# Two-layer decoder with several attention kinds and mixture-of-experts feed-forward stages

A Trainium2 kernel in raw Bass, and a series of changes to it. Each change is traced through the code, then its result is given.

The kernel runs seven stages, A to G, over four batches in three loops: A, B, C and the front of D, then the relative-position attention of D, then the rest of D with E, F and G. Each engine has its own instruction stream in one block. Weights stay in SBUF tiles that the sync queue loads once, while many stage buffers are cut from one shared `arena`. Between the first and second loops the stage D operands travel through DRAM tensors such as `q_s` and `k_s`, and `sp_D` loads them again for each turn and stores `y1` and `y2`. Ordering between engines comes from semaphores, whose wait targets inside the loops grow by a fixed count per turn, and `Chain` makes the Vector engine wait on its own results.

## The inputs

The reference program's inputs, by name, type and shape:

~~~text
x: float32 [4, 512, 128]
ctx_1024: float32 [4, 154, 128]
mask_SxS2_bk1: bool [512, 154]
mask_BxS2_bf0: bool [4, 154]
L0_attn_W_q: float32 [128, 128]
L0_attn_b_q: float32 [128]
L0_attn_W_k: float32 [128, 128]
L0_attn_b_k: float32 [128]
L0_attn_W_v: float32 [128, 128]
L0_attn_b_v: float32 [128]
L0_attn_W_o: float32 [128, 128]
L0_attn_b_o: float32 [128]
L0_xattn_Wq: float32 [128, 128]
L0_xattn_bq: float32 [128]
L0_xattn_Wk: float32 [128, 128]
L0_xattn_bk: float32 [128]
L0_xattn_Wv: float32 [128, 128]
L0_xattn_bv: float32 [128]
L0_xattn_Wo: float32 [128, 128]
L0_xattn_bo: float32 [128]
L0_ffn_Wg: float32 [8, 128]
L0_ffn_W1: float32 [8, 128, 512]
L0_ffn_b1: float32 [8, 512]
L0_ffn_W2: float32 [8, 512, 128]
L0_ffn_b2: float32 [8, 128]
L1_attn_Wq: float32 [128, 128]
L1_attn_bq: float32 [128]
L1_attn_Wk: float32 [128, 128]
L1_attn_bk: float32 [128]
L1_attn_Wv: float32 [128, 128]
L1_attn_bv: float32 [128]
L1_attn_Wo: float32 [128, 128]
L1_attn_bo: float32 [128]
L1_attn_rel_k: float32 [257, 8]
L1_attn_rel_v: float32 [257, 8]
L1_xattn_Wq: float32 [128, 128]
L1_xattn_bq: float32 [128]
L1_xattn_Wk: float32 [128, 128]
L1_xattn_bk: float32 [128]
L1_xattn_Wv: float32 [128, 128]
L1_xattn_bv: float32 [128]
L1_xattn_Wo: float32 [128, 128]
L1_xattn_bo: float32 [128]
L1_ffn_g1: float32 [128]
L1_ffn_g2: float32 [128]
L1_ffn_wq: float32 [128, 1024]
L1_ffn_wk: float32 [128, 256]
L1_ffn_wv: float32 [128, 256]
L1_ffn_wo: float32 [1024, 128]
L1_ffn_router_w: float32 [128, 8]
L1_ffn_router_b: float32 [8]
L1_ffn_w1: float32 [8, 128, 256]
L1_ffn_w2: float32 [8, 128, 256]
L1_ffn_w3: float32 [8, 256, 128]
~~~

## The kernel

This version passes the check below. Parts that the changes do not touch are left out, as marked.

~~~python
from contextlib import ExitStack
import concourse.bass as bass
from concourse import mybir
ALU = mybir.AluOpType
ACT = mybir.ActivationFunctionType
AX = mybir.AxisListType
F32 = mybir.dt.float32
BF16 = mybir.dt.bfloat16
P = 128
B = 4
S = 512
NT = S // P
H = 16
DK = P // H
KS = 154
KP = 160
REP = 4
HALF = H // 2 * KP
NCH = HALF // P
NPER = KP // 32
VW = P + H
MASKED = -1e30
LN_EPS = 1e-5
ATT_EPS = 1e-6
RMS_EPS = 1e-6
E1, HID1 = 8, 512
E2, HID2 = 8, 256
CAP = B * S // 8
HQ, HKV, KD = 16, 4, 64
NG = HQ // HKV
NU = S // DK
RELW = NU - 1 + S
RVS = S - P + S
SOFT = 1.0 / DK ** 0.5
COLB = ["A_bq", "B_bq", "B_bk", "D_bq", "D_bk", "E_bq", "E_bk"]
ROWB = ["A_bk", "A_bv", "A_bo", "B_bv", "B_bo", "D_bv", "D_bo", "E_bv", "E_bo", "F_g1", "F_g2", "G_rb", "rank", "index"]
SQW = ["A_q", "A_k", "A_v", "A_o", "B_q", "B_k", "B_v", "B_o", "D_q", "D_k", "D_v", "D_o", "E_q", "E_k", "E_v", "E_o"]
SQC = ["ident", "block", "mask_i", "tri", "ones"]
class Chain:
    def __init__(self, eng, sem, per_turn):
        self.eng, self.sem, self.per_turn = eng, sem, per_turn
    def turn(self, index):
        self.base, self.n = index * self.per_turn, 0
    def __call__(self, ins):
        self.n += 1
        ins.then_inc(self.sem, 1)
        self.eng.wait_ge(self.sem, self.base + self.n)
    def end(self):
        assert self.n == self.per_turn, (self.n, self.per_turn)
def decoder(nc, t, out, last="G"):
    stages = "ABCDEFG"[: "ABCDEFG".index(last) + 1]
    NX3 = len(stages) - 4
    ctx = ExitStack()
    with ctx:
        def sb(name, shape, dt=F32):
            return ctx.enter_context(nc.sbuf_tensor(name, shape, dt))
        def sem(name):
            return ctx.enter_context(nc.semaphore(name))
        ps = ctx.enter_context(nc.psum_tensor("ps", [P, 8, 512], F32))
        sqw = sb("sqw", [P, len(SQW), P])
        w = {n: sqw[:, i, :] for i, n in enumerate(SQW)}
        sqc = sb("sqc", [P, len(SQC), P])
        c = {n: sqc[:, i, :] for i, n in enumerate(SQC)}
        colb = sb("colb", [P, len(COLB) + E1 * HID1 // P])
        rowb = sb("rowb", [P, len(ROWB), P])
        row = {n: rowb[:, i, :] for i, n in enumerate(ROWB)}
        identb = sb("identb", [P, P], BF16)
        causal = sb("causal", [P, P], BF16)
        dec_row = sb("dec_row", [P, S])
        dec_col = sb("dec_col", [P, NT])
        vmask = sb("vmask", [P, NPER, P + 96])
        rmask = sb("rmask", [P, P + 64])
        xmask = sb("xmask", [P, NT, REP * KP], BF16)
        amask = sb("amask", [P, NT, KP], BF16)
        kmask = sb("kmask", [P, B, KP], BF16)
        rk = sb("rk", [P, RELW])
        rv = sb("rv", [P, RVS * DK])
        cwg = sb("cwg", [P, E1])
        cw1 = sb("cw1", [P, E1, HID1])
# ... lines 80 to 101 left out
        tmp = sb("tmp", [P, S])
        ctxT = sb("ctxT", [P, 2, KP])
        onehot = sb("onehot", [P, NT, P])
        ohsum = sb("ohsum", [P, 2 * E2])
        ARENA = 11296
        arena = sb("arena", [P, ARENA])
        used = [0]
        def cut(n):
            used[0] += n
            assert used[0] <= ARENA, used[0]
            return arena[:, used[0] - n:used[0]]
        amask_in, kmask_in = (cut(NT * KS).bitcast(mybir.dt.int32).rearrange("p (t k) -> p t k", k=KS) for _ in range(2))
        s_const = sem("s_const")
        s_prep = sem("s_prep")
        s_zero = sem("s_zero")
        SH = [{n: sem(f"s_{n}{i}") for n in ("x", "ctx", "xn", "var", "root", "tr", "xT", "ch", "wo")} for i in range(2)]
        s_xout = sem("s_xout")
        s_store = sem("s_store")
        NLN = (4, NX3)
        NNORM = (4, [0, 1, 3, 4][NX3])
        NWO = (2, 1 + (NX3 > 0))
        DH = dict(A=(0, 0), B=(0, 1), C=(0, 2), D=(0, 3), E=(1, 0), F=(1, 1), G=(1, 2))
        s_aq, s_akv, s_aqr, s_akvr, s_akvp, s_abd, s_aout, s_aao = map(sem, (
            "s_aq", "s_akv", "s_aqr", "s_akvr", "s_akvp", "s_abd", "s_aout", "s_aao"))
        XA = {}
# ... lines 127 to 129 left out
        NXH = 2 * NT
        def arena_A():
            used[0] = 0
            return dict(qf=cut(S), kf=cut(S), v1=cut(NT * 2 * P), bd=cut(2 * P), den=cut(S))
        TA = arena_A()
        def pe_transpose(pe, b, k, src=xn):
            ph, g = DH[k]
            s = SH[ph]
            pe.wait_ge(s["xn"], b * (NLN[ph] * NT) + (g + 1) * NT)
            for i in range(NT):
                ins = nc.tensor.transpose(ps[:, 0, i * P:(i + 1) * P], src[:, i, :], c["ident"])
            ins.then_inc(s["tr"], 1)
            pe.wait_ge(s["xT"], b * NLN[ph] + g + 1)
        def act_transpose(act, b, k):
            ph, g = DH[k]
            act.wait_ge(SH[ph]["tr"], b * NLN[ph] + g + 1)
            nc.scalar.copy(xnT[:, :], ps[:, 0, :]).then_inc(SH[ph]["xT"], 1)
        def dve_norm(dve, ch, b, k, keep=None):
            ph, g = DH[k]
            s = SH[ph]
# ... lines 150 to 155 left out
            ch(ins)
            nc.vector.tensor_scalar(var[:, :], mv[:, :, 1], LN_EPS, None, ALU.add).then_inc(s["var"], 1)
            dve.wait_ge(s["root"], b * NNORM[ph] + g + 1)
            ch(nc.vector.reciprocal(rstd[:, :], root[:, :]))
            for i in range(NT):
                ins = nc.vector.tensor_scalar(xn[:, i, :], x[:, i, :], mv[:, i, 0:1], rstd[:, i:i + 1],
                                        ALU.subtract, ALU.mult)
                if keep is None:
                    ins.then_inc(s["xn"], 1)
            if keep is not None:
                keep(ins)
        def act_root(act, b, k, second=0):
            ph, g = DH[k]
            g += second + (k == "G")
            act.wait_ge(SH[ph]["var"], b * NNORM[ph] + g + 1)
            nc.scalar.activation(root[:, :], var[:, :], ACT.Sqrt).then_inc(SH[ph]["root"], 1)
        def pe_project(pe, b, ph, g, wo):
            for i in range(NT):
                ins = nc.tensor.matmul(ps[:, 7, i * P:(i + 1) * P], aoT[:, i * P:(i + 1) * P], wo,
                                       start=True, stop=True)
            ins.then_inc(SH[ph]["wo"], 1)
        def dve_residual(dve, ch, b, ph, g, bo):
            dve.wait_ge(SH[ph]["wo"], b * NWO[ph] + g + 1)
            ch(nc.vector.tensor_tensor(tmp[:, :].rearrange("p (a n) -> p a n", a=NT),
                                       ps[:, 7, :].rearrange("p (a n) -> p a n", a=NT),
                                       bo.unsqueeze(1).to_broadcast([P, NT, P]), ALU.add))
            ch(nc.vector.tensor_tensor(x[:, :, :], x[:, :, :],
                                       tmp[:, :].rearrange("p (a n) -> p a n", a=NT), ALU.add))
        def pe_A(pe, b):
            pe_transpose(pe, b, "A")
            nc.tensor.matmul(ps[:, 1, :], w["A_q"], xnT[:, :], start=True, stop=True).then_inc(s_aq, 1)
            for i in range(NT):
                o = ps[:, 2 + i // 2, (i % 2) * 256:(i % 2) * 256 + 256]
                nc.tensor.matmul(o, xnT[:, i * P:(i + 1) * P], sqw[:, 1:3, :].rearrange("p a n -> p (a n)"),
                                 start=True, stop=True).then_inc(s_akv, 1)
            pe.wait_ge(s_akvr, b * NT + NT)
            for i in range(NT):
                ins = nc.tensor.matmul(ps[:, 4, 0:256], TA["kf"][:, i * P:(i + 1) * P],
                                       TA["v1"][:, i * 256:(i + 1) * 256], start=(i == 0), stop=(i == NT - 1))
            ins.then_inc(s_akvp, 1)
            pe.wait_ge(s_abd, b * 2 + 2)
            for j in range(2):
                nc.tensor.matmul(ps[:, 5 + j, :], TA["bd"][:, j * P:(j + 1) * P], TA["qf"],
                                 start=True, stop=True).then_inc(s_aout, 1)
            pe.wait_ge(s_aao, b + 1)
            pe_project(pe, b, 0, 0, w["A_o"])
        def act_A(act, b):
            act_root(act, b, "A")
            act_transpose(act, b, "A")
            act.wait_ge(s_aq, b + 1)
            nc.scalar.activation(q_t[:, :], ps[:, 1, :], ACT.Relu, bias=colb[:, 0:1]).then_inc(s_aqr, 1)
        def dve_A(dve, ch, b):
            dve_norm(dve, ch, b, "A")
            v1 = TA["v1"].rearrange("p (a n) -> p a n", a=NT)
            for i in range(NT):
# ... lines 211 to 215 left out
                nc.vector.tensor_scalar(TA["kf"][:, i * P:(i + 1) * P], tmp[:, i * P:(i + 1) * P], 0.0,
                                        dec_col[:, i:i + 1], ALU.max, ALU.mult).then_inc(s_akvr, 1)
            dve.wait_ge(s_aqr, b + 1)
            nc.vector.tensor_tensor(TA["qf"], q_t[:, :], dec_row[:, :], ALU.mult).then_inc(s_abd, 1)
            dve.wait_ge(s_akvp, b + 1)
            nc.vector.tensor_tensor(TA["bd"].rearrange("p (a n) -> p a n", a=2),
                                    ps[:, 4, 0:256].rearrange("p (a n) -> p a n", a=2),
                                    c["block"].unsqueeze(1).to_broadcast([P, 2, P]), ALU.mult).then_inc(s_abd, 1)
            dve.wait_ge(s_aout, b * 2 + 2)
            ch(nc.vector.tensor_scalar(TA["den"], ps[:, 6, :], ATT_EPS, None, ALU.add))
# ... lines 226 to 229 left out
        TX = dict(kt=cut(KP), kbd=cut(H * KP), vs=cut(2 * NCH * VW), d0=cut(HALF), d1=cut(HALF),
# ... lines 231 to 234 left out
        def pe_X(pe, b, k):
            s = XA[k]
            pe.wait_ge(SH[DH[k][0]]["ctx"], b * 32 + 32)
            flat = ctxT[:, :, :].rearrange("p a n -> p (a n)")
            nc.tensor.matmul(ps[:, 1, 0:KP], w[k + "_k"], flat[:, 0:KP], start=True, stop=True).then_inc(s["kv"], 1)
            for j in range(NPER):
                o = ps[:, 2 + j // 4, (j % 4) * P:(j % 4 + 1) * P]
                ins = nc.tensor.matmul(o, flat[:, j * P % KP:j * P % KP + P], w[k + "_v"], start=True, stop=True)
            ins.then_inc(s["kv"], 1)
            pe_transpose(pe, b, k)
            nc.tensor.matmul(ps[:, 4, :], w[k + "_q"], xnT[:, :], start=True, stop=True).then_inc(s["qp"], 1)
            mask = bmask if k == "B" else xmask
            pe.wait_ge(s["kbd"], b + 1)
            pe.wait_ge(s["vs"], b + 1)
            pe.wait_ge(s["qt"], b + 1)
            if k == "B":
                pe.wait_ge(s["mask"], b + 1)
            def scores(n):
                i, half, bank = n // 2, n % 2, 3 * (n % 2)
                if n >= 2:
                    pe.wait_ge(s["o"], b * NXH + n - 1)
                for j in range(3):
                    at, width = j * 512, min(512, HALF - j * 512)
                    nc.tensor.matmul(ps[:, bank + j, 0:width], q_t[:, i * P:(i + 1) * P],
                                     TX["kbd"][:, half * HALF + at:half * HALF + at + width], start=True, stop=False)
                    ins = nc.tensor.matmul(ps[:, bank + j, 0:width], identb[:, :],
                                           mask[:, i, at % KP:at % KP + width], start=False, stop=True)
                ins.then_inc(s["sc"], 1)
            scores(0)
            for n in range(NXH):
                if n + 1 < NXH:
                    scores(n + 1)
                half, bank = n % 2, 3 * (n % 2)
                d = TX["d%d" % (n % 2)]
                pe.wait_ge(s["exp"], b * NXH + n + 1)
                rounds = [(0, 4), (4, 8), (8, NCH)]
                for r, (c0, c1) in enumerate(rounds):
                    m = 3 * n + r
                    if m >= 2:
                        pe.wait_ge(s["ptc"], b * 3 * NXH + m - 1)
                    for cc in range(c0, c1):
                        ins = nc.tensor.transpose(ps[:, 6 + m % 2, (cc - c0) * P:(cc - c0 + 1) * P],
                                                  d[:, cc * P:(cc + 1) * P], c["ident"])
                    ins.then_inc(s["pt"], 1)
                for r, (c0, c1) in enumerate(rounds):
                    pe.wait_ge(s["ptc"], b * 3 * NXH + 3 * n + r + 1)
                    for cc in range(c0, c1):
                        ins = nc.tensor.matmul(ps[:, bank + 2, 256:256 + VW], TX["pt"][:, cc * P:(cc + 1) * P],
                                               vs[:, half * NCH + cc, :], start=(cc == 0), stop=(cc == NCH - 1))
                ins.then_inc(s["pv"], 1)
            pe.wait_ge(s["o"], b * NXH + NXH)
            for i in range(NT):
                ins = nc.tensor.transpose(ps[:, 0, i * P:(i + 1) * P], TX["ao"][:, i * P:(i + 1) * P], c["ident"])
            ins.then_inc(s["aT"], 1)
            pe.wait_ge(s["aTc"], b + 1)
            pe_project(pe, b, DH[k][0], 1, w[k + "_o"])
        def act_X(act, b, k):
            s = XA[k]
            qb, kb = COLB.index(k + "_bq"), COLB.index(k + "_bk")
            act.wait_ge(s["kv"], b * 2 + 1)
            nc.scalar.activation(TX["kt"], ps[:, 1, 0:KP], ACT.Identity, bias=colb[:, kb:kb + 1]).then_inc(s["kt"], 1)
            act_root(act, b, k)
            act_transpose(act, b, k)
            act.wait_ge(s["qp"], b + 1)
            nc.scalar.activation(q_t[:, :], ps[:, 4, :], ACT.Identity, bias=colb[:, qb:qb + 1]).then_inc(s["qt"], 1)
            scale = SOFT if k == "B" else 1.0 / KS ** 0.5
            def copies(n):
# ... lines 302 to 316 left out
        def dve_X(dve, ch, b, k):
# ... lines 318 to 329 left out
            def shift(n):
# ... lines 331 to 337 left out
                nc.vector.tensor_tensor(TX["d%d" % (n % 2)].rearrange("p (h k) -> p h k", h=8), sc,
                                        m.unsqueeze(2).to_broadcast([P, 8, KP]), ALU.subtract).then_inc(s["sub"], 1)
                gg = TX["g"][:, 8 * (n % 2):8 * (n % 2) + 8]
                rr = TX["r"][:, 8 * (n % 2):8 * (n % 2) + 8]
# ... lines 342 to 378 left out
        def bc(a, *shape):
            return a.to_broadcast([P, *shape])
        gt = {n: sb("gt_" + n, [P, NT, E1]) for n in ("logit", "eq", "oh1", "oh2", "sel", "pos", "junk")}
        gs = {n: sb("gs_" + n, [P, NT]) for n in ("m1", "m2", "top", "e2", "s1", "s2", "t1", "t2", "a1", "a2", "cy", "cz")}
        def dve_first(ch, logits, best, oh, done=None):
            ch(nc.vector.tensor_reduce(best[:, :], logits, AX.X, ALU.max))
            ch(nc.vector.tensor_tensor(gt["eq"][:, :, :], logits, bc(best[:, :].unsqueeze(2), NT, E1), ALU.is_ge))
# ... lines 386 to 389 left out
        SC = {n: sem("s_c_" + n) for n in ("gate", "oh", "ohT", "ohTc", "b2", "h", "hs", "y", "acc")}
        used[0] = 0
        TC = dict(h0=cut(4 * S), h1=cut(4 * S), ohT=cut(S))
# ... lines 393 to 428 left out
        def act_C(act, b):
            act_root(act, b, "C")
            act_transpose(act, b, "C")
            for e in range(E1):
# ... lines 433 to 437 left out
                for j in range(NC1):
                    m = e * NC1 + j
                    act.wait_ge(SC["h"], b * E1 * NC1 + m + 1)
                    nc.scalar.activation(TC["h%d" % (e % 2)][:, j * S:(j + 1) * S], ps[:, 4 + m % 2, :], ACT.Gelu,
                                         bias=colb[:, len(COLB) + m:len(COLB) + m + 1]).then_inc(SC["hs"], 1)
        def dve_C(dve, ch, b):
            dve_norm(dve, ch, b, "C")
# ... lines 445 to 457 left out
        SD = {n: sem("s_d_" + n) for n in ("kp", "kt", "qt", "v", "spill", "ld", "a", "sc", "max", "exp", "t", "ptc", "pv",
                                           "y", "yst", "ch", "ao", "at")}
        used[0] = 0
        TD = dict(kt=cut(S), v=cut(S), qi=cut(H * NU), nmax=cut(NU), rsum=cut(NU), y1=cut(S), y2=cut(S), ao2=cut(S),
# ... lines 462 to 464 left out
        q_s, k_s, v_s, x_s, y1_s, y2_s = (nc.dram_tensor(n, (B, P, S), F32, kind="Internal").ap()
                                          for n in ("q_s", "k_s", "v_s", "x_s", "y1_s", "y2_s"))
        def turns_D(eng, body):
            for u in (0, 1):
                body(u, u, u)
            with eng.Fori(1, NU // 2 - 1) as v:
                for s in (0, 1):
                    body(2 * v + s, s, 2)
            for s in (0, 1):
                body(NU - 2 + s, s, 2)
# ... lines 475 to 482 left out
        def act_D0(act, b):
            act_root(act, b, "D")
            act_transpose(act, b, "D")
            kb = COLB.index("D_bk")
            act.wait_ge(SD["kp"], b * 3 + 2)
            nc.scalar.activation(TD["kt"], ps[:, 5, :], ACT.Identity, bias=colb[:, kb:kb + 1]).then_inc(SD["kt"], 1)
        def dve_D0(dve, ch, b):
            dve_norm(dve, ch, b, "D")
            qb = COLB.index("D_bq")
            dve.wait_ge(SD["kp"], b * 3 + 1)
            nc.vector.tensor_scalar(q_t[:, :], ps[:, 4, :], colb[:, qb:qb + 1], SOFT, ALU.add, ALU.mult)\
                .then_inc(SD["qt"], 1)
            dve.wait_ge(SD["kp"], b * 3 + 3)
# ... lines 496 to 498 left out
        def sp_D0(sp, b):
            one = lambda a: a[bass.ds(b, 1)].rearrange("o p n -> p (o n)")
            sp.wait_ge(SD["qt"], b + 1)
            sp.dma_start(one(q_s), q_t[:, :]).then_inc(SD["spill"], 16)
            sp.dma_start(one(x_s), x[:, :, :].rearrange("p i n -> p (i n)")).then_inc(SD["spill"], 16)
            sp.wait_ge(SD["kt"], b + 1)
            sp.dma_start(one(k_s), TD["kt"]).then_inc(SD["spill"], 16)
            sp.wait_ge(SD["v"], b + 1)
            sp.dma_start(one(v_s), TD["v"]).then_inc(SD["spill"], 16)
            sp.wait_ge(SD["spill"], b * 64 + 64)
        LD = 16 * (3 + DK)
        def sp_D(sp, b):
            sp.wait_ge(SD["y"], b * NU)
            one = lambda a: a[bass.ds(b, 1)].rearrange("o p n -> p (o n)")
            sp.dma_start(q_t[:, :], one(q_s)).then_inc(SD["ld"], 16)
            sp.dma_start(TD["kt"], one(k_s)).then_inc(SD["ld"], 16)
            sp.dma_start(TD["v"], one(v_s)).then_inc(SD["ld"], 16)
            other = q_s.rearrange("c p q -> (c p) q").rearrange("(h b d) q -> b d h q", b=B, d=DK)
            for i in range(DK):
                sp.dma_start(TD["qi"][i * DK:(i + 1) * DK, :].rearrange("d (h u) -> d h u", h=H),
                             other[bass.ds(b, 1), :, :, i * NU:(i + 1) * NU].rearrange("o d h u -> (o d) h u"))\
                    .then_inc(SD["ld"], 16)
            sp.wait_ge(SD["y"], b * NU + NU)
            sp.dma_start(one(y1_s), TD["y1"]).then_inc(SD["yst"], 16)
            sp.dma_start(one(y2_s), TD["y2"]).then_inc(SD["yst"], 16)
            sp.wait_ge(SD["yst"], b * 32 + 32)
        def pe_D(pe, b):
            pe.wait_ge(SD["ld"], b * LD + LD)
            rvv = rv[:, :].rearrange("p (a o d) -> p o a d", o=NU, d=DK)
            def scores(u, s):
                pe.wait_ge(SD["a"], b * (2 * NU) + u * 2 + 2)
                nc.tensor.matmul(ps[:, s, :], TD["a%d" % s], TD["kt"], start=True, stop=False)
                nc.tensor.matmul(ps[:, s, :], ai[:, s, :], rk[:, bass.ds(NU - 1 - u, S)],
                                 start=False, stop=True).then_inc(SD["sc"], 1)
            def flip(u, s):
                pe.wait_ge(SD["exp"], b * NU + u + 1)
                for j in range(NT):
                    ins = nc.tensor.transpose(ps[:, 2 + s, j * P:(j + 1) * P], TD["p%d" % s][:, j * P:(j + 1) * P],
                                              c["ident"])
                ins.then_inc(SD["t"], 1)
            def values(u, s, first=False):
                pe.wait_ge(SD["ptc"], b * NU + u + 1)
                if not first:
                    pe.wait_ge(SD["y"], b * NU + u - 1)
                for j in range(NT):
# ... lines 544 to 547 left out
                    ins = nc.tensor.matmul(ps[:, 4 + s, P:P + 64].rearrange("p (o i d) -> p o i d", o=1, i=DK), pt,
                                           rvv[:, bass.ds(u, 1), a0:a0 + DK, :],
                                           start=False, stop=(j == NT - 1), skip_group_check=True)
                ins.then_inc(SD["pv"], 1)
            scores(0, 0)
# ... lines 553 to 559 left out
            values(1, 1, True)
            with pe.Fori(1, NU // 2 - 1) as v:
                for s in (1, 0):
                    u = 2 * v + 2 - s
# ... lines 564 to 569 left out
        def act_D(act, b):
            def body(u, s, nth):
                act.wait_ge(SD["max"], b * NU + u + 1)
                nc.scalar.activation(TD["p%d" % s], ps[:, s, :], ACT.Exp, bias=TD["nmax"][:, bass.ds(u, 1)],
                                     accum_out=TD["rsum"][:, bass.ds(u, 1)]).then_inc(SD["exp"], 1)
                act.wait_ge(SD["t"], b * NU + u + 1)
                if nth == 2:
                    act.wait_ge(SD["pv"], b * NU + u - 1)
                nc.scalar.copy(TD["pt%d" % s], ps[:, 2 + s, :]).then_inc(SD["ptc"], 1)
            turns_D(act, body)
        def dve_D(dve, b):
            chd = Chain(dve, SD["ch"], 2)
            y1 = TD["y1"].rearrange("p (d u) -> p d u", d=DK)
            y2 = TD["y2"].rearrange("p (d u) -> p d u", d=DK)
            dve.wait_ge(SD["yst"], b * 32)
            def top(u, s):
                dve.wait_ge(SD["sc"], b * NU + u + 1)
                nc.vector.tensor_reduce(TD["nmax"][:, bass.ds(u, 1)], ps[:, s, :], AX.X, ALU.max, negate=True)\
                    .then_inc(SD["max"], 1)
            def rows(u, s):
                chd.turn(b * NU + u)
                o = ps[:, 4 + s, :]
                wt, wv = TD["wt%d" % s], TD["w%d" % s]
                dve.wait_ge(SD["pv"], b * NU + u + 1)
                nc.vector.reciprocal(TD["r%d" % s], TD["rsum"][:, bass.ds(u, 1)])
                chd(nc.vector.tensor_tensor(wt, o[:, 0:P + 64], rmask[:, :], ALU.mult))
                nc.vector.tensor_reduce(wv[:, 0:DK], wt[:, 0:P].rearrange("p (h e) -> p e h", h=H), AX.X, ALU.add)
                chd(nc.vector.tensor_reduce(wv[:, DK:16], wt[:, P:P + 64].rearrange("p (i d) -> p d i", i=DK), AX.X, ALU.add))
                nc.vector.tensor_scalar(y1[:, :, bass.ds(u, 1)].rearrange("p d o -> p (d o)"), wv[:, 0:DK],
                                        TD["r%d" % s], None, ALU.mult)
                nc.vector.tensor_scalar(y2[:, :, bass.ds(u, 1)].rearrange("p d o -> p (d o)"), wv[:, DK:16],
                                        TD["r%d" % s], None, ALU.mult).then_inc(SD["y"], 1)
                chd.end()
            top(0, 0)
            top(1, 1)
            top(2, 0)
            rows(0, 0)
            with dve.Fori(1, NU // 2 - 1) as v:
                for s in (1, 0):
                    u = 2 * v + 2 - s
# ... lines 610 to 615 left out
        def pool_D(pool, b):
# ... lines 617 to 619 left out
            def spread(u, s, nth):
                if nth == 2:
                    pool.wait_ge(SD["sc"], b * NU + u - 1)
                nc.gpsimd.tensor_tensor(TD["a%d" % s].rearrange("p (h i) -> p h i", h=H),
                                        qu[:, bass.ds(u, 1), :].to_broadcast([P, H, DK]),
                                        c["block"].rearrange("p (h i) -> p h i", h=H), ALU.mult).then_inc(SD["a"], 1)
                nc.gpsimd.tensor_tensor(ai[0:64, s, :].rearrange("p (h i) -> p h i", h=H),
                                        qi[0:64, :, bass.ds(u, 1)].to_broadcast([64, H, DK]),
                                        c["mask_i"][0:64, :].rearrange("p (h i) -> p h i", h=H), ALU.mult)\
                    .then_inc(SD["a"], 1)
            turns_D(pool, spread)
# ... lines 631 to 638 left out
        def pe_D1(pe, b):
            pe.wait_ge(SD["at"], b + 1)
            pe_project(pe, b, 1, 0, w["D_o"])
        def dve_D1(dve, ch, b):
            dve.wait_ge(SD["ao"], b * (2 * H * 16) + 2 * H * 16)
            nc.vector.tensor_tensor(aoT[:, :], aoT[:, :], TD["ao2"], ALU.add).then_inc(SD["at"], 1)
            dve_residual(dve, ch, b, 1, 0, row["D_bo"])
        SF = {n: sem("s_f_" + n) for n in ("kp", "kt", "kr", "vp", "v", "qp", "qt", "qr", "sc", "max", "exp", "nrm", "t",
                                           "ptc", "pv", "ao", "wo")}
        used[0] = 0
        TF = dict(t0=cut(S), t1=cut(S), u0=cut(S), u1=cut(S), v=cut(NT * HKV * KD), nmax=cut(2), rsum=cut(2), rinv=cut(2),
# ... lines 650 to 653 left out
        NTQ = HQ * KD // P
        NUF = HQ * NT
# ... lines 656 to 747 left out
            def copy(n):
                wd = (n % NT + 1) * P
                act.wait_ge(SF["t"], b * NUF + n + 1)
                if n >= 2:
                    act.wait_ge(SF["pv"], b * NUF + n - 1)
                nc.scalar.copy(TF["pt%d" % (n % 2)][:, 0:wd], ps[:, 2 + n % 2, 0:wd]).then_inc(SF["ptc"], 1)
# ... lines 754 to 759 left out
        def gather(act, b, a):
            act.wait_ge(SF["pv"], b * NUF + (a + 1) * 2 * NT)
            if a >= 2:
                act.wait_ge(SF["wo"], b * NTQ + a - 1)
            nc.scalar.copy(TF["ao%d" % (a % 2)], ps[:, 4, :]).then_inc(SF["ao"], 1)
        def dve_F(dve, ch, b):
# ... lines 766 to 787 left out
            def top(n):
                wd = (n % NT + 1) * P
                dve.wait_ge(SF["sc"], b * NUF + n + 1)
                if n >= 2:
                    dve.wait_ge(SF["exp"], b * NUF + n - 1)
                nc.vector.tensor_reduce(TF["nmax"][:, n % 2:n % 2 + 1], ps[:, n % 2, 0:wd], AX.X, ALU.max, negate=True)\
                    .then_inc(SF["max"], 1)
            def norm(n):
                wd = (n % NT + 1) * P
                dve.wait_ge(SF["exp"], b * NUF + n + 1)
                ch(nc.vector.reciprocal(TF["rinv"][:, n % 2:n % 2 + 1], TF["rsum"][:, n % 2:n % 2 + 1]))
                nc.vector.tensor_scalar(TF["p%d" % (n % 2)][:, 0:wd], TF["p%d" % (n % 2)][:, 0:wd],
                                        TF["rinv"][:, n % 2:n % 2 + 1], None, ALU.mult).then_inc(SF["nrm"], 1)
            rotate(0)
            rotate(1)
# ... lines 803 to 812 left out
        def pool_F(pool, b):
            for a in range(NTQ):
                pool.wait_ge(SF["qt"], b * NTQ + a + 1)
                if a >= 4:
                    pool.wait_ge(SF["pv"], b * NUF + (a - 3) * 2 * NT)
                nc.gpsimd.tensor_tensor(TF["q%d" % (a % 4)], TF["t%d" % (a % 2)], TF["u%d" % (a % 2)], ALU.add)\
                    .then_inc(SF["qr"], 1)
        SG = {n: sem("s_g_" + n) for n in ("gate", "d", "e2", "pre", "cum", "h", "a", "p", "hs", "y", "acc")}
        used[0] = 0
        TG = dict(**{n + str(i): cut(S) for n in ("a", "p") for i in range(2)}, h0=cut(2 * S), h1=cut(2 * S),
# ... lines 823 to 865 left out
            def linear(m):
                act.wait_ge(SG["h"], b * 2 * NM2 + 2 * m + 1)
                if m >= 2:
                    act.wait_ge(SG["p"], b * NM2 + m - 1)
                nc.scalar.copy(TG["a%d" % (m % 2)], ps[:, 2 + m % 2, :]).then_inc(SG["a"], 1)
# ... lines 871 to 882 left out
        def dve_G(dve, ch, b):
            V = nc.vector
# ... lines 885 to 887 left out
            S_ = {n: a[:, :] for n, a in gs.items()}
# ... lines 889 to 916 left out
            dve.wait_ge(SG["e2"], b + 1)
            ch(V.tensor_scalar(S_["t1"], S_["e2"], 1.0, None, ALU.add))
            ch(V.reciprocal(S_["s1"], S_["t1"]))
            ch(V.tensor_tensor(S_["s2"], S_["e2"], S_["s1"], ALU.mult))
# ... lines 921 to 923 left out
            ch(V.tensor_tensor(junk, pos, cum[:, :, 1, :], ALU.add))
            ch(V.tensor_scalar(pos, pos, float(CAP), None, ALU.is_lt))
            ch(V.tensor_tensor(oh1, oh1, pos, ALU.mult))
            ch(V.tensor_scalar(junk, junk, float(CAP), None, ALU.is_lt))
            ch(V.tensor_tensor(oh2, oh2, junk, ALU.mult))
            idx = row["index"][:, 0:E2].unsqueeze(1).to_broadcast([P, NT, E2])
# ... lines 930 to 946 left out
            ch(ins)
            for e in range(E2):
                for m in range(NC2 * (e + 1), NC2 * (e + 2)):
                    if m < NM2:
                        product(m)
                dve.wait_ge(SG["y"], b * E2 + e + 1)
                for i in range(NT):
                    ins = V.scalar_tensor_tensor(x[:, i, :], ps[:, 6 + e % 2, i * P:(i + 1) * P],
                                                 sel[:, i, e:e + 1], x[:, i, :], ALU.mult, ALU.add)
                ins.then_inc(SG["acc"], 1)
                dve.wait_ge(SG["acc"], b * E2 + e + 1)
        block = ctx.enter_context(nc.Block())
        CONST = ["sqw", "sqc", "colb", "rowb", "identb", "causal", "dec_row", "dec_col", "vmask", "rmask", "xmask",
                 "amask_in", "kmask_in", "rk", "rv", "cwg", "cw1", "cw2", "cb2", "fwq", "fwk", "fwv", "fwo", "rot", "gwr",
                 "gw1", "gw2", "gw3"]
        tiles = dict(sqw=sqw, sqc=sqc, colb=colb, rowb=rowb, identb=identb, causal=causal, dec_row=dec_row,
                     dec_col=dec_col, vmask=vmask, rmask=rmask, xmask=xmask, amask_in=amask_in, kmask_in=kmask_in, rk=rk, rv=rv,
                     cwg=cwg, cw1=cw1, cw2=cw2, cb2=cb2, fwq=fwq, fwk=fwk, fwv=fwv, fwo=fwo, rot=rot, gwr=gwr,
                     gw1=gw1, gw2=gw2, gw3=gw3)
        NCONST = 16 * len(CONST)
        @block.sync
        def _(sp):
            for name in CONST:
                if name in ("rowb", "kmask_in"):
                    src = t[name].unsqueeze(0).to_broadcast([P] + list(t[name].shape))
                else:
                    src = t[name]
                dst = tiles[name]
                sp.dma_start(dst[tuple(slice(None) for _ in dst.shape)], src).then_inc(s_const, 16)
            def load_ctx(b, ph):
                for a in range(2):
                    sp.dma_start(ctxT[:, a, :], t["ctxT"][bass.ds(b, 1)].rearrange("o d k -> d (o k)"))\
                        .then_inc(SH[ph]["ctx"], 16)
            for b in range(B):
                sp.dma_start(x[:, :, :], t["x"][bass.ds(b, 1)].rearrange("o (t p) d -> p (o t) d", p=P))\
                    .then_inc(SH[0]["x"], 16)
                load_ctx(b, 0)
                sp_D0(sp, b)
            for b in range(B):
                sp_D(sp, b)
            for b in range(B):
                sp.dma_start(x[:, :, :].rearrange("p i n -> p (i n)"),
                             x_s[bass.ds(b, 1)].rearrange("o p n -> p (o n)")).then_inc(SH[1]["x"], 16)
                load_ctx(b, 1)
                sp_D1(sp, b)
                if last == "G":
                    sp.wait_ge(SG["acc"], b * E2 + E2)
                else:
                    sp.wait_ge(s_xout, b + 1)
                sp.dma_start(out[bass.ds(b, 1)].rearrange("o (t p) d -> p (o t) d", p=P), x[:, :, :]).then_inc(s_store, 16)
                sp.wait_ge(s_store, b * 16 + 16)
        @block.tensor
        def _(pe):
            pe.wait_ge(s_const, NCONST)
            pe.wait_ge(s_zero, 1)
            with pe.Fori(0, B) as b:
                pe_A(pe, b)
                pe_X(pe, b, "B")
                pe_C(pe, b)
                pe_D0(pe, b)
            with pe.Fori(0, B) as b:
                pe_D(pe, b)
            with pe.Fori(0, B) as b:
                pe_D1(pe, b)
                if "E" in stages:
                    pe_X(pe, b, "E")
                if "F" in stages:
                    pe_F(pe, b)
                if "G" in stages:
                    pe_G(pe, b)
        @block.scalar
        def _(act):
            act.wait_ge(s_const, NCONST)
            with act.Fori(0, B) as b:
                act_A(act, b)
                act_X(act, b, "B")
                act_C(act, b)
                act_D0(act, b)
            with act.Fori(0, B) as b:
                act_D(act, b)
            with act.Fori(0, B) as b:
                if "E" in stages:
                    act_X(act, b, "E")
                if "F" in stages:
                    act_F(act, b)
                if "G" in stages:
                    act_G(act, b)
        @block.vector
        def _(dve):
            dve.wait_ge(s_const, NCONST)
            nc.vector.memset(amask[:, :, KS:KP], MASKED)
            nc.vector.memset(kmask[:, :, KS:KP], MASKED)
            nc.vector.tensor_scalar(amask[:, :, 0:KS], amask_in[:, :, :], MASKED, None, ALU.mult)
            nc.vector.tensor_scalar(kmask[:, :, 0:KS], kmask_in[:, :, :], MASKED, None, ALU.mult).then_inc(s_prep, 1)
            dve.wait_ge(s_prep, 1)
            dve.wait_ge(s_zero, 1)
            ch = Chain(dve, SH[0]["ch"], CH["first"])
            with dve.Fori(0, B) as b:
                ch.turn(b)
                dve.wait_ge(SH[0]["x"], b * 16 + 16)
                dve_A(dve, ch, b)
                dve_X(dve, ch, b, "B")
                dve_C(dve, ch, b)
                dve_D0(dve, ch, b)
                ch.end()
            with dve.Fori(0, B) as b:
                dve_D(dve, b)
            ch = Chain(dve, SH[1]["ch"], CH[last])
            with dve.Fori(0, B) as b:
                ch.turn(b)
                dve.wait_ge(SH[1]["x"], b * 16 + 16)
                dve_D1(dve, ch, b)
                if "E" in stages:
                    dve_X(dve, ch, b, "E")
                if "F" in stages:
                    dve_F(dve, ch, b)
                if "G" in stages:
                    dve_G(dve, ch, b)
                if last != "G":
                    nc.vector.tensor_copy(tmp[:, 0:1], x[:, 0, 0:1]).then_inc(s_xout, 1)
                ch.end()
        @block.gpsimd
        def _(pool):
            pool.wait_ge(s_const, NCONST)
            nc.gpsimd.memset(onehot[:, :, :], 0.0)
            nc.gpsimd.memset(ohsum[:, :], 0.0)
            nc.gpsimd.memset(ai[:, :, :], 0.0).then_inc(s_zero, 1)
            with pool.Fori(0, B) as b:
                pool_X(pool, b, "B")
            with pool.Fori(0, B) as b:
                pool_D(pool, b)
            with pool.Fori(0, B) as b:
                if "E" in stages:
                    pool_X(pool, b, "E")
                if "F" in stages:
                    pool_F(pool, b)
CH = {"first": 75, "D": 2, "E": 55, "F": 130, "G": 176}
def arrays_of(inputs):
    import ml_dtypes
    import numpy as np
    g = {k: np.asarray(v) for k, v in inputs.items()}
    f = np.float32
    d = {}
    d["x"] = g["x"]
    ctxT = np.zeros((B, P, KP), f)
    ctxT[:, :, :KS] = g["ctx_1024"].transpose(0, 2, 1)
    d["ctxT"] = ctxT
    sq = {"A_q": g["L0_attn_W_q"].T, "A_k": g["L0_attn_W_k"].T, "A_v": g["L0_attn_W_v"].T, "A_o": g["L0_attn_W_o"].T}
    for k, n, tr in (("B", "L0_xattn", True), ("D", "L1_attn", True), ("E", "L1_xattn", False)):
        for m in "qkvo":
            a = g[f"{n}_W{m}"]
            sq[f"{k}_{m}"] = a.T if tr else a
    d["sqw"] = np.stack([sq[n] for n in SQW], 1)
    r = np.arange(P)
    con = {"ident": np.eye(P), "block": r[:, None] // DK == r[None] // DK,
           "mask_i": (r[:, None] // DK == r[None] % DK) & (r[:, None] < 64),
           "tri": r[:, None] <= r[None], "ones": np.ones((P, P))}
    d["sqc"] = np.stack([con[n] for n in SQC], 1).astype(f)
    names = {"A": "L0_attn_b_", "B": "L0_xattn_b", "D": "L1_attn_b", "E": "L1_xattn_b"}
    vec = {f"{k}_b{m}": g[names[k] + m] for k in names for m in "qkvo"}
    d["colb"] = np.concatenate([np.stack([vec[n] for n in COLB], 1),
                                g["L0_ffn_b1"].reshape(-1, P).T], 1)
    rb = np.zeros(P, f)
    rb[:E2] = g["L1_ffn_router_b"]
    vec.update(F_g1=g["L1_ffn_g1"], F_g2=g["L1_ffn_g2"], G_rb=rb, rank=(E1 - r).astype(f), index=r.astype(f))
    d["rowb"] = np.stack([vec[n] for n in ROWB], 0)
    bf = ml_dtypes.bfloat16
    d["identb"] = np.eye(P).astype(bf)
    d["causal"] = np.where(r[:, None] < r[None], MASKED, 0.0).astype(bf)
    dec = np.exp(-np.arange(S, dtype=f) / S).astype(f)
    d["dec_row"] = np.broadcast_to(dec, (P, S))
    d["dec_col"] = dec.reshape(NT, P).T
    vm = np.zeros((P, NPER, P + 96), f)
    for j in range(NPER):
        at = j * P + r
        vm[:, j, 96:] = ((at // KP)[:, None] == (r // DK)[None]) & ((at % KP) < KS)[:, None]
    d["vmask"] = vm
    rm = np.zeros((P, P + 64), f)
    rm[:, :P] = con["block"]
    rm[:, P:] = (r % DK)[:, None] == (np.arange(64) // DK)[None]
    d["rmask"] = rm
    q = np.arange(S)
    xm = np.full((S, KP), MASKED, f)
    xm[:, :KS] = np.where(np.arange(KS)[None] > q[:, None], MASKED, 0.0)
    d["xmask"] = np.tile(xm, (1, REP)).reshape(NT, P, REP * KP).transpose(1, 0, 2).astype(bf)
    d["amask_in"] = g["mask_SxS2_bk1"].astype(np.int32).reshape(NT, P, KS).transpose(1, 0, 2)
    d["kmask_in"] = g["mask_BxS2_bf0"].astype(np.int32)
    M = (len(g["L1_attn_rel_k"]) - 1) // 2
    dist = NU * np.arange(DK)[:, None] + (NU - 1) - np.arange(RELW)[None]
    rk = np.zeros((P, RELW), f)
    rk[:DK * DK] = g["L1_attn_rel_k"][np.clip(dist, -M, M) + M].transpose(0, 2, 1).reshape(DK * DK, RELW)
    d["rk"] = rk
    dist = np.arange(RVS)[None] - r[:, None] - (S - P)
    d["rv"] = g["L1_attn_rel_v"][np.clip(dist, -M, M) + M].reshape(P, RVS * DK)
    d["cwg"] = g["L0_ffn_Wg"].T
    d["cw1"] = g["L0_ffn_W1"].transpose(1, 0, 2)
    d["cw2"] = g["L0_ffn_W2"].reshape(-1, P, P).transpose(1, 0, 2)
    cb2 = np.zeros((P, P), f)
    cb2[:E1] = g["L0_ffn_b2"]
    d["cb2"] = cb2
    half = KD // 2
    swap = lambda a: a.reshape(P, -1, 2, half)[:, :, ::-1].reshape(P, -1)
    d["fwq"] = np.stack([g["L1_ffn_wq"], swap(g["L1_ffn_wq"])], 1)
    d["fwk"] = np.stack([g["L1_ffn_wk"], swap(g["L1_ffn_wk"])], 1)
    d["fwv"] = g["L1_ffn_wv"]
    d["fwo"] = g["L1_ffn_wo"].reshape(-1, P, P).transpose(1, 0, 2)
    th = 10000.0 ** (-np.arange(0, KD, 2, dtype=f) / KD)
    tick = np.tile(np.outer(np.arange(S, dtype=f), th), (1, 2)).astype(f).T
    sign = np.where(np.arange(KD) < half, -1.0, 1.0)[:, None].astype(f)
    cos, sin = np.cos(tick), np.sin(tick) * sign
    two = lambda a: np.concatenate([a, a], 0)
    d["rot"] = np.stack([two(cos) / 8, two(sin) / 8, two(cos), two(sin)], 1).astype(f)
    d["gwr"] = g["L1_ffn_router_w"]
    for n in ("1", "2"):
        d["gw" + n] = g["L1_ffn_w" + n].transpose(1, 0, 2)
    d["gw3"] = g["L1_ffn_w3"].reshape(-1, P, P).transpose(1, 0, 2)
    return {k: np.ascontiguousarray(v) for k, v in d.items()}
def program(arrays, last="G"):
    import concourse.bacc as bacc
    nc = bacc.Bacc("TRN2", target_bir_lowering=False, num_devices=1)
    t = {n: nc.dram_tensor(f"in_{n}", a.shape, mybir.dt.from_np(a.dtype), kind="ExternalInput").ap()
         for n, a in arrays.items()}
    out = nc.dram_tensor("out", (B, S, P), F32, kind="ExternalOutput").ap()
    decoder(nc, t, out, last)
    return nc
def kernel(**inputs):
    from concourse.bass_utils import run_bass_kernel_spmd
    arrays = arrays_of(inputs)
    nc = program(arrays)
    r = run_bass_kernel_spmd(nc, [{f"in_{n}": a for n, a in arrays.items()}], core_ids=[0])
    return r.results[0]["out"]
~~~

## The check

Each version is built for the chip and then run in the instruction-level simulator with its race detector on. The run must end, and the outputs must be finite and agree with the reference within bounds. A version can fail by a data race (a PSUM bank conflict among them), a semaphore race, a deadlock, NaN or inf, wrong values, a read of memory that it has not written, or a refusal by the build. The simulator fills memory that was never written with NaN and refuses most reads of bytes that still belong to an earlier tile.

## Change 1, to the kernel above

~~~diff
--- before.py
+++ after.py
@@ -35,7 +35,7 @@
 COLB = ["A_bq", "B_bq", "B_bk", "D_bq", "D_bk", "E_bq", "E_bk"]
 ROWB = ["A_bk", "A_bv", "A_bo", "B_bv", "B_bo", "D_bv", "D_bo", "E_bv", "E_bo", "F_g1", "F_g2", "G_rb", "rank", "index"]
 SQW = ["A_q", "A_k", "A_v", "A_o", "B_q", "B_k", "B_v", "B_o", "D_q", "D_k", "D_v", "D_o", "E_q", "E_k", "E_v", "E_o"]
-SQC = ["ident", "block", "mask_i", "tri", "ones"]
+SQC = ["ident", "block", "mask_i", "tri", "ones", "causal"]
 class Chain:
     def __init__(self, eng, sem, per_turn):
         self.eng, self.sem, self.per_turn = eng, sem, per_turn
@@ -111,6 +111,7 @@
             assert used[0] <= ARENA, used[0]
             return arena[:, used[0] - n:used[0]]
         amask_in, kmask_in = (cut(NT * KS).bitcast(mybir.dt.int32).rearrange("p (t k) -> p t k", k=KS) for _ in range(2))
+        xmask_in = cut(NT * KP).rearrange("p (t k) -> p t k", k=KP)
         s_const = sem("s_const")
         s_prep = sem("s_prep")
         s_zero = sem("s_zero")
@@ -508,7 +509,6 @@
             sp.wait_ge(SD["spill"], b * 64 + 64)
         LD = 16 * (3 + DK)
         def sp_D(sp, b):
-            sp.wait_ge(SD["y"], b * NU)
             one = lambda a: a[bass.ds(b, 1)].rearrange("o p n -> p (o n)")
             sp.dma_start(q_t[:, :], one(q_s)).then_inc(SD["ld"], 16)
             sp.dma_start(TD["kt"], one(k_s)).then_inc(SD["ld"], 16)
@@ -581,7 +581,6 @@
             chd = Chain(dve, SD["ch"], 2)
             y1 = TD["y1"].rearrange("p (d u) -> p d u", d=DK)
             y2 = TD["y2"].rearrange("p (d u) -> p d u", d=DK)
-            dve.wait_ge(SD["yst"], b * 32)
             def top(u, s):
                 dve.wait_ge(SD["sc"], b * NU + u + 1)
                 nc.vector.tensor_reduce(TD["nmax"][:, bass.ds(u, 1)], ps[:, s, :], AX.X, ALU.max, negate=True)\
@@ -956,11 +955,11 @@
                 ins.then_inc(SG["acc"], 1)
                 dve.wait_ge(SG["acc"], b * E2 + e + 1)
         block = ctx.enter_context(nc.Block())
-        CONST = ["sqw", "sqc", "colb", "rowb", "identb", "causal", "dec_row", "dec_col", "vmask", "rmask", "xmask",
+        CONST = ["sqw", "sqc", "colb", "rowb", "dec_row", "dec_col", "vmask", "rmask", "xmask_in",
                  "amask_in", "kmask_in", "rk", "rv", "cwg", "cw1", "cw2", "cb2", "fwq", "fwk", "fwv", "fwo", "rot", "gwr",
                  "gw1", "gw2", "gw3"]
-        tiles = dict(sqw=sqw, sqc=sqc, colb=colb, rowb=rowb, identb=identb, causal=causal, dec_row=dec_row,
-                     dec_col=dec_col, vmask=vmask, rmask=rmask, xmask=xmask, amask_in=amask_in, kmask_in=kmask_in, rk=rk, rv=rv,
+        tiles = dict(sqw=sqw, sqc=sqc, colb=colb, rowb=rowb, dec_row=dec_row,
+                     dec_col=dec_col, vmask=vmask, rmask=rmask, xmask_in=xmask_in, amask_in=amask_in, kmask_in=kmask_in, rk=rk, rv=rv,
                      cwg=cwg, cw1=cw1, cw2=cw2, cb2=cb2, fwq=fwq, fwk=fwk, fwv=fwv, fwo=fwo, rot=rot, gwr=gwr,
                      gw1=gw1, gw2=gw2, gw3=gw3)
         NCONST = 16 * len(CONST)
@@ -999,6 +998,7 @@
         def _(pe):
             pe.wait_ge(s_const, NCONST)
             pe.wait_ge(s_zero, 1)
+            pe.wait_ge(s_prep, 1)
             with pe.Fori(0, B) as b:
                 pe_A(pe, b)
                 pe_X(pe, b, "B")
@@ -1034,6 +1034,10 @@
         @block.vector
         def _(dve):
             dve.wait_ge(s_const, NCONST)
+            nc.vector.tensor_copy(identb[:, :], c["ident"])
+            nc.vector.tensor_copy(causal[:, :], c["causal"])
+            for r in range(REP):
+                nc.vector.tensor_copy(xmask[:, :, r * KP:(r + 1) * KP], xmask_in)
             nc.vector.memset(amask[:, :, KS:KP], MASKED)
             nc.vector.memset(kmask[:, :, KS:KP], MASKED)
             nc.vector.tensor_scalar(amask[:, :, 0:KS], amask_in[:, :, :], MASKED, None, ALU.mult)
@@ -1082,7 +1086,6 @@
                     pool_F(pool, b)
 CH = {"first": 75, "D": 2, "E": 55, "F": 130, "G": 176}
 def arrays_of(inputs):
-    import ml_dtypes
     import numpy as np
     g = {k: np.asarray(v) for k, v in inputs.items()}
     f = np.float32
@@ -1100,7 +1103,8 @@
     r = np.arange(P)
     con = {"ident": np.eye(P), "block": r[:, None] // DK == r[None] // DK,
            "mask_i": (r[:, None] // DK == r[None] % DK) & (r[:, None] < 64),
-           "tri": r[:, None] <= r[None], "ones": np.ones((P, P))}
+           "tri": r[:, None] <= r[None], "ones": np.ones((P, P)),
+           "causal": np.where(r[:, None] < r[None], MASKED, 0.0)}
     d["sqc"] = np.stack([con[n] for n in SQC], 1).astype(f)
     names = {"A": "L0_attn_b_", "B": "L0_xattn_b", "D": "L1_attn_b", "E": "L1_xattn_b"}
     vec = {f"{k}_b{m}": g[names[k] + m] for k in names for m in "qkvo"}
@@ -1110,9 +1114,6 @@
     rb[:E2] = g["L1_ffn_router_b"]
     vec.update(F_g1=g["L1_ffn_g1"], F_g2=g["L1_ffn_g2"], G_rb=rb, rank=(E1 - r).astype(f), index=r.astype(f))
     d["rowb"] = np.stack([vec[n] for n in ROWB], 0)
-    bf = ml_dtypes.bfloat16
-    d["identb"] = np.eye(P).astype(bf)
-    d["causal"] = np.where(r[:, None] < r[None], MASKED, 0.0).astype(bf)
     dec = np.exp(-np.arange(S, dtype=f) / S).astype(f)
     d["dec_row"] = np.broadcast_to(dec, (P, S))
     d["dec_col"] = dec.reshape(NT, P).T
@@ -1128,7 +1129,7 @@
     q = np.arange(S)
     xm = np.full((S, KP), MASKED, f)
     xm[:, :KS] = np.where(np.arange(KS)[None] > q[:, None], MASKED, 0.0)
-    d["xmask"] = np.tile(xm, (1, REP)).reshape(NT, P, REP * KP).transpose(1, 0, 2).astype(bf)
+    d["xmask_in"] = xm.reshape(NT, P, KP).transpose(1, 0, 2)
     d["amask_in"] = g["mask_SxS2_bk1"].astype(np.int32).reshape(NT, P, KS).transpose(1, 0, 2)
     d["kmask_in"] = g["mask_BxS2_bf0"].astype(np.int32)
     M = (len(g["L1_attn_rel_k"]) - 1) // 2
~~~

The change builds `identb`, `causal` and `xmask` on the Vector engine from fp32 constants, staging `xmask_in` in `arena`, adds a PE wait on `s_prep`, and deletes one wait each from `sp_D` and `dve_D`. Two things are to be checked: whether `s_prep` reaching 1 covers all the new copies, and whether each turn of `sp_D` and `dve_D` overwrites its buffers only after their previous use.

Six copies fill the tiles: one each for `identb` and `causal`, and REP = 4 for `xmask`. They stand behind `dve.wait_ge(s_const, NCONST)`, now 16 * 26 = 416, which includes `sqc` and `xmask_in`. Four Vector instructions follow, the last carrying `.then_inc(s_prep, 1)`. The incrementing instruction is itself a Vector compute instruction issued after all six copies, so this increment covers all six, and the PE waits for it. `xmask_in` takes `arena` columns 1232 to 1871, inside `TA["v1"]`, and `dve_A` runs only after `dve.wait_ge(s_prep, 1)`.

In `sp_D` the kept `sp.wait_ge(SD["y"], b * NU + NU)` leaves `SD["y"]` at the next turn's b * 64, the number the deleted line asked for. The kept wait for the turn's 32 counts of `SD["yst"]` precedes the next 11 loads. `pe_D` waits for their 176 counts before `scores(0, 0)`, and `top(0, 0)` waits for `SD["sc"]` from that `scores`. `rows` comes behind `top`, so it rewrites `y1` and `y2` after both stores landed.

Verdict: it passes the check.

Result: the version passed the check.

## Change 2, on top of change 1

~~~diff
--- before.py
+++ after.py
@@ -998,7 +998,6 @@
         def _(pe):
             pe.wait_ge(s_const, NCONST)
             pe.wait_ge(s_zero, 1)
-            pe.wait_ge(s_prep, 1)
             with pe.Fori(0, B) as b:
                 pe_A(pe, b)
                 pe_X(pe, b, "B")
@@ -1162,17 +1161,16 @@
         d["gw" + n] = g["L1_ffn_w" + n].transpose(1, 0, 2)
     d["gw3"] = g["L1_ffn_w3"].reshape(-1, P, P).transpose(1, 0, 2)
     return {k: np.ascontiguousarray(v) for k, v in d.items()}
-def program(arrays, last="G"):
-    import concourse.bacc as bacc
-    nc = bacc.Bacc("TRN2", target_bir_lowering=False, num_devices=1)
+def program(nc, arrays, last="G"):
     t = {n: nc.dram_tensor(f"in_{n}", a.shape, mybir.dt.from_np(a.dtype), kind="ExternalInput").ap()
          for n, a in arrays.items()}
     out = nc.dram_tensor("out", (B, S, P), F32, kind="ExternalOutput").ap()
     decoder(nc, t, out, last)
-    return nc
 def kernel(**inputs):
-    from concourse.bass_utils import run_bass_kernel_spmd
+    import concourse.bacc as _bacc
+    from concourse.bass_utils import run_bass_kernel_spmd as _run
     arrays = arrays_of(inputs)
-    nc = program(arrays)
-    r = run_bass_kernel_spmd(nc, [{f"in_{n}": a for n, a in arrays.items()}], core_ids=[0])
+    nc = _bacc.Bacc("TRN2", target_bir_lowering=False, num_devices=1)
+    program(nc, arrays)
+    r = _run(nc, [{f"in_{n}": a for n, a in arrays.items()}], core_ids=[0])
     return r.results[0]["out"]
~~~

The change deletes the PE's wait on `s_prep` ahead of its first loop and makes `program` take an `nc` that `kernel` builds. Two things are to be checked: whether every PE read of `identb`, `xmask` and `causal` is ordered after the Vector copies that fill them, and whether `program` builds the same kernel and output on the `nc` passed to it.

On the Vector queue the copies into `identb`, `causal` and `xmask` come first, then the instruction with `.then_inc(s_prep, 1)`, then `dve.wait_ge(s_prep, 1)`, and only then the first loop. There `dve_A` calls `dve_norm(dve, ch, b, "A")` with `keep` left at None, so each of the NT = 4 normalising instructions increments `s["xn"]`. The PE block holds nothing but waits before `pe_A`, whose `pe_transpose` starts with `pe.wait_ge(s["xn"], b * (NLN[ph] * NT) + (g + 1) * NT)`. At b = 0 and g = 0 that is 4, and those increments are issued after the Vector engine's own wait on `s_prep`. The read of `identb` in `scores` and every other PE read stand behind this wait, so all of them follow the copies.

`kernel` calls `_bacc.Bacc("TRN2", target_bir_lowering=False, num_devices=1)` with the arguments that `program` used before. `program` still declares the `in_{n}` inputs and `out` on that object and calls `decoder(nc, t, out, last)` with `last="G"`. `_run` receives that `nc` and the same input dictionary, and `kernel` returns the same `"out"`.

Verdict: it passes the check.

Result: the version passed the check.

## Change 3, to the kernel above

~~~diff
--- before.py
+++ after.py
@@ -508,7 +508,6 @@
             sp.wait_ge(SD["spill"], b * 64 + 64)
         LD = 16 * (3 + DK)
         def sp_D(sp, b):
-            sp.wait_ge(SD["y"], b * NU)
             one = lambda a: a[bass.ds(b, 1)].rearrange("o p n -> p (o n)")
             sp.dma_start(q_t[:, :], one(q_s)).then_inc(SD["ld"], 16)
             sp.dma_start(TD["kt"], one(k_s)).then_inc(SD["ld"], 16)
@@ -581,7 +580,6 @@
             chd = Chain(dve, SD["ch"], 2)
             y1 = TD["y1"].rearrange("p (d u) -> p d u", d=DK)
             y2 = TD["y2"].rearrange("p (d u) -> p d u", d=DK)
-            dve.wait_ge(SD["yst"], b * 32)
             def top(u, s):
                 dve.wait_ge(SD["sc"], b * NU + u + 1)
                 nc.vector.tensor_reduce(TD["nmax"][:, bass.ds(u, 1)], ps[:, s, :], AX.X, ALU.max, negate=True)\
~~~

The change deletes the wait on `SD["y"]` at the top of `sp_D` and the wait on `SD["yst"]` at the top of `dve_D`. Two things are to be checked: whether `rows` writes `y1` and `y2` only after the previous turn's stores have read them, and whether each turn's loads into `q_t`, `TD["kt"]`, `TD["v"]` and `TD["qi"]` follow the previous turn's last reads.

Both stores of a turn add 16 each to `SD["yst"]`, and `sp.wait_ge(SD["yst"], b * 32 + 32)` ends the turn. By the Trainium skill, page "DMA: Bandwidth & Descriptors", the full count means that the data has landed. Only then does the sync queue issue the next turn's 11 loads. `pe_D` waits for all 176 of their counts with `pe.wait_ge(SD["ld"], b * LD + LD)` before `scores(0, 0)`, and `top(0, 0)` waits for the `SD["sc"]` that this call raises. `rows(0, 0)` stands two `top` calls later on the Vector queue, so no write of `y1` or `y2` can precede the stores' reads.

The loads of turn b follow the earlier turn's `sp.wait_ge(SD["y"], b * NU + NU)`, which already reaches the b * 64 of the deleted line. Those 64 increments need `rows` for u = 63, hence `SD["pv"]` from the last `values`, hence the last `scores`. That `scores` waited for 128 counts of `SD["a"]`, two from each of 64 `spread` calls. PE and Pool have therefore finished reading the four buffers.

Verdict: it passes the check.

Result: the version passed the check.

## Change 4, on top of change 2

~~~diff
--- before.py
+++ after.py
@@ -998,6 +998,7 @@
         def _(pe):
             pe.wait_ge(s_const, NCONST)
             pe.wait_ge(s_zero, 1)
+            pe.wait_ge(s_prep, 1)
             with pe.Fori(0, B) as b:
                 pe_A(pe, b)
                 pe_X(pe, b, "B")
@@ -1033,10 +1034,6 @@
         @block.vector
         def _(dve):
             dve.wait_ge(s_const, NCONST)
-            nc.vector.tensor_copy(identb[:, :], c["ident"])
-            nc.vector.tensor_copy(causal[:, :], c["causal"])
-            for r in range(REP):
-                nc.vector.tensor_copy(xmask[:, :, r * KP:(r + 1) * KP], xmask_in)
             nc.vector.memset(amask[:, :, KS:KP], MASKED)
             nc.vector.memset(kmask[:, :, KS:KP], MASKED)
             nc.vector.tensor_scalar(amask[:, :, 0:KS], amask_in[:, :, :], MASKED, None, ALU.mult)
@@ -1085,6 +1082,7 @@
                     pool_F(pool, b)
 CH = {"first": 75, "D": 2, "E": 55, "F": 130, "G": 176}
 def arrays_of(inputs):
+    import ml_dtypes
     import numpy as np
     g = {k: np.asarray(v) for k, v in inputs.items()}
     f = np.float32
~~~

The change adds a PE wait on `s_prep`, removes the Vector copies into `identb`, `causal` and `xmask`, and imports `ml_dtypes` in `arrays_of`. Two things are to be checked: whether the PE's wait on `s_prep` is met by an increment that does not itself depend on the PE, and whether `identb`, `causal` and `xmask` are written before the PE's matmuls read them.

`s_prep` rises by 1 on the `tensor_scalar` into `kmask`, and the Vector engine reaches that instruction after `dve.wait_ge(s_const, NCONST)` alone. `s_const` gets 16 * 26 = 416 from 26 loads that stand first on the sync queue with no wait in front of them. Neither depends on the PE, so the PE's new wait on `s_prep` is met and execution goes on.

In the version it starts from, `CONST` has no entry for `identb`, `causal` or `xmask`, so the sync loop loads none of them. Their contents came from the six `tensor_copy` instructions that the diff deletes, and `import ml_dtypes` adds no array or load. The four Vector instructions that remain, the last of them carrying the increment, write `amask` and `kmask`. At b = 0, `pe_X(pe, b, "B")` calls `scores(0)`, whose second matmul takes `identb[:, :]` as its stationary operand, and that tile has never been written.

`xmask` is empty too, but `mask = bmask if k == "B" else xmask` selects it only for "E", in the third loop, so `identb` is met first.

Verdict: it reads memory that it has not written, or goes out of bounds.

Result: the version read memory that it had not written, or went out of bounds.

~~~text
RuntimeError: Attempt to read data for sbuf tensor identb (id: 10) accessed memory that's uninitialized
~~~
